# A change to a kernel

A Trainium2 kernel in raw Bass. Each change is traced through the code before it is run; then its result is given, and at the end why.

## The inputs

From the reference program:

~~~python
kernel_name = 'mk_perceiver_d1_seqx_r2_73cd9f'
~~~

The reference program's inputs, by name, type and shape:

~~~text
x: float32 [64, 32, 512]
ctx_1024: float32 [64, 257, 512]
mask_BxS2_if0: int32 [64, 257]
L0_xattn_Wk: float32 [512, 512]
L0_xattn_bk: float32 [512]
L0_xattn_Wv: float32 [512, 512]
L0_xattn_bv: float32 [512]
L0_xattn_Wq: float32 [512, 512]
L0_xattn_bq: float32 [512]
L0_xattn_Woff: float32 [80, 512]
L0_xattn_boff: float32 [80]
L0_xattn_Wo: float32 [512, 512]
L0_xattn_bo: float32 [512]
L0_attn_Wq: float32 [512, 512]
L0_attn_Wk: float32 [512, 512]
L0_attn_Wv: float32 [512, 512]
L0_attn_Wlr: float32 [512, 32]
L0_attn_Wo: float32 [512, 512]
L0_attn_conv_q: float32 [512, 4]
L0_attn_conv_k: float32 [512, 4]
L0_attn_conv_v: float32 [512, 4]
L0_attn_W_in_init: float32 [1, 4, 16, 32]
L0_attn_W_out_init: float32 [1, 4, 16, 32]
L0_ffn_gate_w: float32 [8, 512]
L0_ffn_expert_w: float32 [8, 512, 512]
~~~

## The kernel

This version passes the check below. Parts that the changes do not touch are left out, as marked.

~~~python
from contextlib import ExitStack
import numpy as np
import concourse.bass as bass
from concourse import mybir
F32 = mybir.dt.float32
I32 = mybir.dt.int32
ALU = mybir.AluOpType
ACT = mybir.ActivationFunctionType
AX = mybir.AxisListType.X
P = 128
B, L, D = 64, 32, 512
M = 257
H, HD = 16, 32
NK = 5
KC = D // P
HQ = P // HD
BG = 8
NG = B // BG
GT = BG * L
TT = GT // P
C = 16
DI = 4
E = 8
TAIL, HEAD = 8, 36
W = TAIL + HEAD
PAIRS = BG // 2
TILES = B * L // P
SLOTS = (B * L + E * (P - 1)) // P
EPS = 1e-5
NEG = -1e30
ATT_SCALE = float(HD) ** -0.5
MAGIC = 12582912.0
CI, CNEG, CBM, CHM, CCA, CMC = 0, P, 2 * P, 3 * P, 4 * P, 5 * P
CREF = CMC + M
CQ = CREF + 2 * NK
CONE = CQ + 1
CORD = CONE + 1
CTRI = CORD + E
CIOTA = CTRI + P
CROW = CIOTA + P
CN = CROW + TILES
def shape_constants():
# ... lines 43 to 52 left out
    c[:, CMC:CMC + M] = ((np.arange(M) - TAIL) % M)[None, :]
    left = -NK // 2
    c[:, CREF:CREF + 2 * NK] = np.tile(np.arange(left, NK + left), 2)[None, :]
    c[:, CQ] = p % L
# ... lines 57 to 61 left out
    c[:, CROW:CROW + TILES] = (tile // TT * P + p[:, None]) * TT + tile % TT - B * L
    return c
class Count:
    def __init__(self, sem, per=1, base=None):
        self.sem, self.per = sem, per
        self.base = (32 if per == 16 else per + 1) if base is None else base
    def at(self, i, j):
        return i * self.per + j + self.base
class Round:
    def __init__(self, i, p):
        self.i, self.p, self.r = i, p, 2 * i + p
    def next(self):
        return Round(self.i + self.p, 1 - self.p)
    def prev(self):
        return Round(self.i + self.p - 1, 1 - self.p)
def rounds(eng, n, emit, start=0):
    first, p = start // 2, start % 2
    pairs = (n - start - 1) // 2
    with eng.Fori(first, first + pairs) as i:
        emit(Round(i, p), False)
        emit(Round(i, p).next(), False)
    for r in range(start + 2 * pairs, n):
        emit(Round(r // 2, r % 2), r == n - 1)
def runs(t, ahead):
    return not isinstance(t.r, int) or t.r + ahead < NG
class Chain:
    def __init__(self, eng, count, i, settle=None):
        self.eng, self.count, self.i, self.n, self.settle = eng, count, i, 0, settle
    def link(self, instruction):
        self.n += 1
        instruction.then_inc(self.count.sem, 1)
        self.eng.wait_ge(self.count.sem, self.count.at(self.i, self.n))
        if self.settle:
            self.settle(self.eng)
    def close(self):
        assert self.n == self.count.per, (self.n, self.count.per)
def bc(ap, axis, n):
    shape = list(ap.shape)
    return ap.unsqueeze(axis).broadcast_to(shape[:axis] + [n] + shape[axis:])
# ... lines 101 to 103 left out
def layer_norm(nc, m, chain, x, h, stats, mv, rstd, var, std, tiles):
    for t in range(tiles):
        chain.link(nc.vector.bn_stats(stats[:, t, :], x[:, t, :]))
    m.settle(chain.eng)
    for t in range(tiles):
        last = nc.vector.bn_aggr(mv[:, t, :], stats[:, t, :])
    last.then_inc(var.sem, 1)
    chain.eng.wait_ge(std.sem, std.at(chain.i, 1))
    chain.link(nc.vector.reciprocal(rstd[:, 0:tiles], rstd[:, 0:tiles]))
    last = None
    for t in range(tiles):
        last = nc.vector.tensor_scalar(h[:, t, :], x[:, t, :], mv[:, t, 0:1], rstd[:, t:t + 1],
                                       ALU.subtract, ALU.mult)
    return last
LN_LINKS = TT + 1
# ... lines 119 to 138 left out
        sem, value = self.full(i, names[0])
# ... lines 140 to 145 left out
        sem, value = self.used(i, read[0])
# ... lines 147 to 152 left out
        last = max(x for x in range(len(self.names)) if x % self.banks == n)
        sem, value = self.used(i, self.names[last])
        return sem, value - self.read[self.reader[self.names[last]]].per
class Mem:
# ... lines 157 to 159 left out
    def sb(self, name, shape, dt=F32):
        return self.ctx.enter_context(self.nc.sbuf_tensor(f"{self.tag}_{name}", shape, dt))
    def ps(self, name, shape, dt=F32):
        return self.ctx.enter_context(self.nc.psum_tensor(f"{self.tag}_psum_{name}", shape, dt))
    def count(self, name, per=1, base=None):
        self.counts.append(Count(self.ctx.enter_context(self.nc.semaphore(f"{self.tag}_sem_{name}")), per, base))
        return self.counts[-1]
    def start(self, eng):
        for c in self.counts:
            if c.base:
                eng.sem_inc(c.sem, c.base)
    def settle(self, eng):
        if self.passed is None:
            self.passed = self.ctx.enter_context(self.nc.semaphore(f"{self.tag}_sem_passed"))
        eng.sem_inc(self.passed, 1)
def project_phase(nc, a, k):
    with ExitStack() as ctx:
        m = Mem(nc, ctx, "pj")
        xs = [m.sb(f"x{p}", [P, TT, D]) for p in range(2)]
        h = m.sb("h", [P, TT, D])
        hT = [m.sb(f"hT{p}", [P, KC, GT]) for p in range(2)]
        QT = [m.sb(f"QT{p}", [P, KC, GT]) for p in range(2)]
        off = m.sb("off", [P, TT, H * NK])
        stats, mv, rstd = m.sb("st", [P, TT, 6]), m.sb("mv", [P, TT, 2]), m.sb("rs", [P, TT])
        Wq, bq = m.sb("Wq", [P, KC, D]), m.sb("bq", [P, KC])
        Woff, boff = m.sb("Woff", [P, KC, H * NK]), m.sb("boff", [P, H * NK])
# ... lines 186 to 192 stand in the diff
        x_in = [m.count(f"x_in{p}", 16) for p in range(2)]
        q_out = [m.count(f"q_out{p}", 16) for p in range(2)]
        w_in, wq_in = m.count("w_in"), m.count("wq_in")
# ... lines 196 to 204 stand in the diff
        @block.sync
        def _(sp):
            def load(t):
                sp.wait_ge(h_done.sem, h_done.at(t.r - 1, 0))
                sp.dma_start(xs[t.p][:], a["x_tok"][bass.ds(t.r, 1)].rearrange("o t p d -> (o p) t d")).then_inc(x_in[t.p].sem, 16)
            load(Round(0, 0))
            sp.dma_start(k["const"][:], a["const"]).then_inc(w_in.sem, 16)
            load(Round(0, 1))
            sp.dma_start(Wq[:], a["xWq"]).then_inc(wq_in.sem, 16)
            sp.dma_start(bq[:], a["xbq"]).then_inc(wq_in.sem, 16)
            sp.dma_start(Woff[:], a["xWoff"]).then_inc(wq_in.sem, 16)
            sp.dma_start(boff[:], a["xboff"].partition_broadcast(P)).then_inc(wq_in.sem, 16)
            sp.dma_start(mask_i[:], a["mask"]).then_inc(wq_in.sem, 16)
            rounds(sp, NG, lambda t, last: load(t), 2)
            for name, w in k["weights"].items():
                src = a[name].partition_broadcast(P) if len(a[name].shape) == 1 else a[name]
                sp.dma_start(w[:], src).then_inc(w_in.sem, 16)
            sp.wait_ge(w_in.sem, w_in.at(0, 16 * (1 + len(k["weights"]))))
# ... lines 223 to 228 stand in the diff
                chain = Chain(dve, link, t.r)
# ... lines 230 to 246 stand in the diff
                pairs = bass.ds(t.r * PAIRS, PAIRS)
# ... lines 248 to 278 stand in the diff
            step = Chain(dve, plink, 0)
            step.link(nc.vector.tensor_copy(mask_f[:], mask_i[:]))
            step.link(nc.vector.tensor_scalar(mask_f[:], mask_f[:], -1.0, 1.0, ALU.mult, ALU.add))
            step.link(nc.vector.tensor_reduce(length[:], mask_f[:], AX, ALU.add))
            nc.vector.tensor_scalar_add(length[:], length[:], -1.0).then_inc(len_in.sem, 1)
            dve.wait_ge(len_ps.sem, len_ps.at(0, 1))
            step.link(nc.vector.tensor_copy(length_all[:, 0, :], ps_l[:, 0:B]))
            step.link(nc.vector.reciprocal(length_all[:, 1, :], length_all[:, 0, :]))
            for j, full in enumerate(span):
                pairs = bc(length_all[:, j, :], 2, NK).rearrange("p (u v) k -> p u v k", v=2)
# ... lines 289 to 295 stand in the diff
            nc.vector.tensor_copy(k["flag"], ps_l[0:1, 256:257]).then_inc(flag_done.sem, 1)
        @block.tensor
        def _(pe):
            def transposes(t):
                pe.wait_ge(h_done.sem, h_done.at(t.r, 1))
                pe.wait_ge(hT_done.sem, hT_done.at(t.r, 0))
                for j in range(TT):
                    for c in range(KC):
                        last = nc.tensor.transpose(ps_t[:, j, c * P:(c + 1) * P], h[:, j, c * P:(c + 1) * P], k["ident"])
                last.then_inc(tr_done.sem, 1)
            def group(t, last):
                pe.wait_ge(hT_done.sem, hT_done.at(t.r, TT))
                pe.wait_ge(qT_done.sem, qT_done.at(t.r, 0))
                for e in range(KC):
                    for c in range(KC):
                        mm = nc.tensor.matmul(ps_q[:, e, :], Wq[:, c, e * P:(e + 1) * P], hT[t.p][:, c, :],
                                              start=(c == 0), stop=(c == KC - 1))
                mm.then_inc(q_done.sem, 1)
# ... lines 314 to 320 stand in the diff
                                              start=(c == 0), stop=(c == KC - 1))
                mm.then_inc(o_done.sem, 1)
            pe.wait_ge(w_in.sem, w_in.at(0, 16))
            transposes(Round(0, 0))
            pe.wait_ge(wq_in.sem, wq_in.at(0, 5 * 16))
            pe.wait_ge(len_in.sem, len_in.at(0, 1))
            nc.tensor.matmul(ps_l[:, 0:B], length[:].broadcast_to([B, P]), k["const"][0:B, CI:CI + B],
                             start=True, stop=True).then_inc(len_ps.sem, 1)
            rounds(pe, NG, group)
            pe.wait_ge(bad_done.sem, bad_done.at(NG, 1))
            nc.tensor.matmul(ps_l[0:1, 256:257], bad[:, NG:NG + 1], k["ones"], start=True, stop=True).then_inc(bad_ps.sem, 1)
        @block.scalar
        def _(act):
            def deviation(t):
                act_deviation(nc, act, t.r, mv, rstd[:], var, std)
            def turned(t):
                act.wait_ge(tr_done.sem, tr_done.at(t.r, 1))
                act.wait_ge(q_done.sem, q_done.at(t.r - 1, 0))
                for j in range(TT):
                    nc.scalar.activation(hT[t.p][:, :, j * P:(j + 1) * P], ps_t[:, j, :].rearrange("p (c n) -> p c n", c=KC),
                                         ACT.Copy).then_inc(hT_done.sem, 1)
            def group(t, last):
                act.wait_ge(q_done.sem, q_done.at(t.r, 1))
                act.wait_ge(q_out[t.p].sem, q_out[t.p].at(t.i, 0))
                act.wait_ge(o_done.sem, o_done.at(t.r - 1, 0))
                for e in range(KC):
                    nc.scalar.activation(QT[t.p][:, e, :], ps_q[:, e, :], ACT.Identity,
                                         bias=bq[:, e:e + 1]).then_inc(qT_done.sem, 1)
                if not last:
                    turned(t.next())
                if runs(t, 2):
                    deviation(t.next().next())
                act.wait_ge(qT_done.sem, qT_done.at(t.r, KC))
                act.dma_start(a["q_scr"][bass.ds(t.r, 1)].rearrange("o p k t -> (o p) k t"), QT[t.p][:]).then_inc(q_out[t.p].sem, 16)
            deviation(Round(0, 0))
            turned(Round(0, 0))
            deviation(Round(0, 1))
            act.wait_ge(wq_in.sem, wq_in.at(0, 5 * 16))
            rounds(act, NG, group)
            for q in q_out:
                act.wait_ge(q.sem, q.at(NG // 2, 0))
class Interpolation:
    def __init__(self, m, nu, wr, ring, stride):
        self.nu, self.wr = nu, wr
        self.tent = [m.sb(f"tent{r}", [P, nu * NK, wr]) for r in range(ring)]
        self.prod = m.sb("prod", [P, nu * NK, wr])
        self.wtent = m.sb("wtent", [P, nu * NK, wr])
        self.A = m.sb("A", [P, nu, stride])
        self.s = m.sb("s", [P, nu, NK])
        self.e = m.sb("e", [P, nu, NK])
        self.top, self.tot = m.sb("top", [P, nu]), m.sb("tot", [P, nu])
    def pool_difference(self, nc, r, rows, ix):
        return nc.gpsimd.tensor_tensor(self.tent[r][:], bc(rows, 1, self.nu * NK), bc(ix, 2, self.wr), ALU.subtract)
# ... lines 374 to 377 left out
    def dve_scores(self, nc, chain, r, S):
        v = "p (u k) m -> p u k m"
        chain.link(nc.vector.tensor_tensor(self.prod[:].rearrange(v, k=NK), self.tent[r][:].rearrange(v, k=NK),
                                           bc(S, 2, NK), ALU.mult))
        chain.link(nc.vector.tensor_reduce(self.s[:].rearrange("p u k -> p (u k)"), self.prod[:], AX, ALU.add))
        chain.link(nc.vector.tensor_reduce(self.top[:], self.s[:], AX, ALU.max))
        return nc.vector.tensor_tensor(self.s[:], self.s[:], bc(self.top[:], 2, NK), ALU.subtract)
    def act_exp(self, nc):
        return nc.scalar.activation(self.e[:], self.s[:], ACT.Exp, scale=0.5 * ATT_SCALE)
    def dve_softmax(self, nc, chain):
        chain.link(nc.vector.tensor_reduce(self.tot[:], self.e[:], AX, ALU.add))
        chain.link(nc.vector.reciprocal(self.tot[:], self.tot[:]))
        return nc.vector.scalar_tensor_tensor(self.e[:], self.e[:], 0.5, bc(self.tot[:], 2, NK), ALU.mult, ALU.mult)
    def weigh(self, eng, r):
        return eng.tensor_tensor(self.wtent[:], self.tent[r][:], bc(self.e[:].rearrange("p u k -> p (u k)"), 2, self.wr),
                                 ALU.mult)
    def dve_sum(self, nc):
        return nc.vector.tensor_reduce(self.A[:, :, 0:self.wr], self.wtent[:].rearrange("p (u k) m -> p u m k", k=NK), AX, ALU.add)
    def dve_weights(self, nc, chain, r):
        chain.link(self.dve_softmax(nc, chain))
        chain.link(self.weigh(nc.vector, r))
        return self.dve_sum(nc)
    DVE_LINKS = 3 + 4
def attend_window_phase(nc, a, k):
    U = 2 * KC
    with ExitStack() as ctx:
# ... lines 404 to 408 left out
        KT, V = [m.sb(f"K{p}", [P, KC, BG, W]) for p in two], [m.sb(f"V{p}", [P, PAIRS, D]) for p in two]
# ... lines 410 to 413 left out
        ps_at, ps_av = m.ps("at", [P, KC, P]), m.ps("av", [P, 2, KC, P])
        c_in = m.count("c_in", 16)
        q_in = [m.count(f"q_in{p}", 16 * HQ) for p in two]
# ... lines 417 to 419 left out
        v_ps, v_cp = m.count("v_ps", PAIRS), m.count("v_cp", PAIRS)
        s_ps = m.count("s_ps", PAIRS)
        diff, ab, tent = m.count("diff", PAIRS), m.count("ab", PAIRS), m.count("tent", PAIRS)
        sc_done, ex_done = m.count("sc", PAIRS), m.count("ex", PAIRS)
        wt_done, wp_done = m.count("wt", PAIRS), m.count("wp", PAIRS)
        A_done, at_ps, at_cp = m.count("A", PAIRS), m.count("at_ps", PAIRS), m.count("at_cp", PAIRS)
        av_ps, av_cp = m.count("av_ps", PAIRS), m.count("av_cp", PAIRS)
        av_ps.base = 2 * PAIRS + 1
        link, xlink = m.count("link", 3), m.count("xlink", 2)
        block = ctx.enter_context(nc.Block())
        @block.sync
        def _(sp):
            def load(t, last=False):
                sp.wait_ge(cw_done.sem, cw_done.at(t.r, 0))
                sp.dma_start(craw[:], a["ctx"][bass.ds(t.r, 1), :, :, 0:W * BG].rearrange("o p c w -> (o p) c w")).then_inc(c_in.sem, 16)
# ... lines 435 to 437 left out
                for hq in range(HQ):
                    rows = slice(hq * HD, (hq + 1) * HD)
                    sp.dma_start(Qblk[t.p][rows, :, :, hq * L:(hq + 1) * L],
                                 a["q_scr"][bass.ds(t.r, 1), rows].rearrange("o p k (b q) -> (o p) k b q", q=L)
                                 ).then_inc(q_in[t.p].sem, 16)
            load(Round(0, 0))
            rounds(sp, NG, load, 1)
        @block.gpsimd
        def _(pool):
# ... lines 447 to 450 left out
            def reorder(t):
                pool.wait_ge(c_in.sem, c_in.at(t.r, 16))
                pool.wait_ge(v_ps.sem, v_ps.at(t.r - 1, 0))
                m.settle(pool)
                nc.gpsimd.tensor_copy(cw[t.p][:, :, :, 0:W], craw[:].rearrange("p c (m b) -> p c b m", b=BG)).then_inc(cw_done.sem, 1)
            def difference(t, j):
                pool.wait_ge(wp_done.sem, wp_done.at(t.r, j - 1))
                ix = k["ix"][:, bass.ds(t.r * PAIRS + j, 1)].rearrange("p u g v k -> p (u g v k)")
                ip.pool_difference(nc, j % 2, k["const"][:, CMC:CMC + W], ix).then_inc(diff.sem, 1)
            def group(t, last):
                for j in range(PAIRS):
                    pool.wait_ge(wt_done.sem, wt_done.at(t.r, j + 1))
                    pool.wait_ge(A_done.sem, A_done.at(t.r, j))
                    m.settle(pool)
                    ip.weigh(nc.gpsimd, j % 2).then_inc(wp_done.sem, 1)
                    if j + 2 < PAIRS:
                        difference(t, j + 2)
                    elif not last:
                        difference(t.next(), j + 2 - PAIRS)
                    if j == 0 and not last:
                        reorder(t.next())
            difference(Round(0, 0), 0)
            difference(Round(0, 0), 1)
            rounds(pool, NG, group)
        @block.vector
        def _(dve):
            def values(t, j):
                dve.wait_ge(v_ps.sem, v_ps.at(t.r, j + 1))
                dve.wait_ge(av_ps.sem, av_ps.at(t.r - 1, j + 1 - PAIRS))
                nc.vector.tensor_tensor(V[t.p][:, j, :], ps_kv[:, j % 2, :], bv[:], ALU.add).then_inc(v_cp.sem, 1)
            def scores(t, j):
# ... lines 482 to 484 left out
                ip.dve_scores(nc, Chain(dve, link, t.r * PAIRS + j), j % 2, S).then_inc(sc_done.sem, 1)
            def group(t, last):
                for j in range(PAIRS):
                    dve.wait_ge(ex_done.sem, ex_done.at(t.r, j + 1))
                    ip.dve_softmax(nc, Chain(dve, xlink, t.r * PAIRS + j)).then_inc(wt_done.sem, 1)
                    if j + 1 < PAIRS:
                        scores(t, j + 1)
                    elif not last:
                        scores(t.next(), 0)
                    for v in ((1, 2), (3,), (), ())[j]:
                        values(t, v)
                    if j == PAIRS - 1 and not last:
                        values(t.next(), 0)
                    dve.wait_ge(wp_done.sem, wp_done.at(t.r, j + 1))
                    dve.wait_ge(at_ps.sem, at_ps.at(t.r, j))
                    ip.dve_sum(nc).then_inc(A_done.sem, 1)
# ... lines 501 to 503 left out
            values(Round(0, 0), 0)
            scores(Round(0, 0), 0)
            rounds(dve, NG, group)
        @block.tensor
        def _(pe):
# ... lines 509 to 515 left out
            def values(t, j):
# ... lines 517 to 520 left out
                for c in range(KC):
                    rows = cw[t.p][:, c, 2 * j:2 * j + 2, :].rearrange("p b m -> p (b m)")
                    mm = nc.tensor.matmul(ps_kv[:, j % 2, :], rows, Wv[:, c, :], start=(c == 0), stop=(c == KC - 1))
                mm.then_inc(v_ps.sem, 1)
            def scores(t, j):
                if j == 0:
                    pe.wait_ge(q_in[t.p].sem, q_in[t.p].at(t.i, 16 * HQ))
# ... lines 528 to 541 left out
            def context(t, j):
# ... lines 543 to 545 left out
                for u in range(U):
                    b, g = u % 2, u // 2
                    rows = slice(b * 64, b * 64 + W)
                    mm = nc.tensor.matmul(ps_av[:, b, g, :], V[t.p][rows, j, g * P:(g + 1) * P], AT[rows, g, :],
                                          start=True, stop=True)
                mm.then_inc(av_ps.sem, 1)
            def group(t, last):
                n = t.next()
                for j in range(PAIRS):
                    turn(t, j)
                    if j + 2 < PAIRS:
                        scores(t, j + 2)
                    elif not last:
                        scores(n, j + 2 - PAIRS)
                    context(t, j)
                    if not last:
                        if j == 0:
                            pe.wait_ge(cw_done.sem, cw_done.at(n.r, 1))
                        for e in (2 * j, 2 * j + 1):
                            keys(n, e) if e < KC else values(n, e - KC)
            pe.wait_ge(zero.sem, zero.at(0, 5))
            first = Round(0, 0)
# ... lines 568 to 576 left out
            rounds(pe, NG, group)
        @block.scalar
        def _(act):
# ... lines 580 to 593 left out
            def group(t, last):
                n = t.next()
                for j in range(PAIRS):
                    if j in (1, 2) and not last:
                        keys(n, 2 * j - 2)
                        keys(n, 2 * j - 1)
                    act.wait_ge(at_ps.sem, at_ps.at(t.r, j + 1))
                    act.wait_ge(av_ps.sem, av_ps.at(t.r, j))
                    nc.scalar.activation(AT[:], ps_at[:], ACT.Copy).then_inc(at_cp.sem, 1)
                    if j + 2 < PAIRS:
                        weights(t, j + 2)
                    elif not last:
                        weights(n, j + 2 - PAIRS)
                    act.wait_ge(av_ps.sem, av_ps.at(t.r, j + 1))
                    if j == 0:
                        act.wait_ge(c_out[t.p].sem, c_out[t.p].at(t.i, 0))
                    for hq in range(HQ):
                        rows = slice(hq * HD, (hq + 1) * HD)
                        mm = nc.scalar.activation(
                            cT[t.p][rows].rearrange("p c (q b) -> p b c q", b=BG)[:, 2 * j:2 * j + 2],
                            ps_av[rows, :, :, hq * L:(hq + 1) * L], ACT.Copy)
                    mm.then_inc(av_cp.sem, 1)
                    if j + 3 < PAIRS:
                        tents(t, j + 3)
                    elif not last:
                        tents(n, j + 3 - PAIRS)
                act.wait_ge(av_cp.sem, av_cp.at(t.r, PAIRS))
                act.dma_start(a["c_scr"][bass.ds(t.r, 1)].rearrange("o p k t -> (o p) k t"), cT[t.p][:]).then_inc(c_out[t.p].sem, 16)
            for e in range(KC):
                keys(Round(0, 0), e)
            tents(Round(0, 0), 0)
            tents(Round(0, 0), 1)
            weights(Round(0, 0), 0)
            weights(Round(0, 0), 1)
            tents(Round(0, 0), 2)
            rounds(act, NG, group)
            for c in c_out:
                act.wait_ge(c.sem, c.at(NG // 2, 0))
def attend_all_phase(nc, a, k):
    MT = [(0, P), (P, P), (2 * P, M - 2 * P)]
    with ExitStack() as ctx:
        m = Mem(nc, ctx, "aa")
        craw, cb = m.sb("craw", [P, KC, M * BG]), m.sb("cb", [P, KC, M])
        Q, Qblk = m.sb("Q", [P, KC, GT]), m.sb("Qb", [P, KC, P])
        KT, V = m.sb("K", [P, KC, M]), m.sb("V", [P, len(MT), D])
        AT, cT = m.sb("AT", [P, len(MT), P]), m.sb("cT", [P, KC, GT])
        Wk, Wv, bk, bv = (k["weights"][n] for n in ("xWk", "xWv", "xbk", "xbv"))
        ip = Interpolation(m, 1, M, 1, M)
# ... lines 642 to 648 left out
        link, plink = m.count("link", KC * ip.DVE_LINKS), m.count("plink", HQ)
        block = ctx.enter_context(nc.Block())
        @block.sync
        def _(sp):
            with sp.Fori(0, NG) as i:
                sp.wait_ge(av_cp.sem, av_cp.at(i * BG, 0))
                sp.dma_start(craw[:], a["ctx"][bass.ds(i, 1)].rearrange("o p c w -> (o p) c w")).then_inc(c_in.sem, 16)
                sp.dma_start(Q[:], a["q_scr"][bass.ds(i, 1)].rearrange("o p k t -> (o p) k t")).then_inc(q_in.sem, 16)
                sp.wait_ge(av_cp.sem, av_cp.at(i * BG + BG, 0))
                sp.dma_start(a["c_scr"][bass.ds(i, 1)].rearrange("o p k t -> (o p) k t"), cT[:]).then_inc(c_out.sem, 16)
            sp.wait_ge(c_out.sem, c_out.at(NG, 0))
        @block.gpsimd
        def _(pool):
# ... lines 662 to 664 left out
            with pool.Fori(0, NG) as i:
                pool.wait_ge(q_in.sem, q_in.at(i, 16))
                m.settle(pool)
                with pool.Fori(0, PAIRS) as u:
                    for v in range(2):
                        r = i * BG + u * 2 + v
                        pool.wait_ge(s_ps.sem, s_ps.at(r, 0))
                        m.settle(pool)
                        steps = Chain(pool, plink, r, m.settle)
                        for hq in range(HQ):
                            rows = slice(hq * HD, hq * HD + HD)
                            steps.link(nc.gpsimd.tensor_copy(Qblk[rows, :, hq * L:(hq + 1) * L],
                                                             Q[rows, :, bass.ds(u * 2 * L + v * L, L)]))
                        pool.sem_inc(qb_done.sem, 1)
                        for g in range(KC):
                            pool.wait_ge(A_done.sem, A_done.at(r, g))
                            ix = k["ix"][:, bass.ds(i * PAIRS + u, 1), g, v, :].rearrange("p b k -> p (b k)")
                            ip.pool_difference(nc, 0, k["const"][:, CMC:CMC + M], ix).then_inc(diff.sem, 1)
                            pool.wait_ge(diff.sem, diff.at(r, g + 1))
        @block.vector
        def _(dve):
            with dve.Fori(0, B) as r:
                chain = Chain(dve, link, r)
                dve.wait_ge(v_ps.sem, v_ps.at(r, 1))
                for t, (_, n) in enumerate(MT):
                    last = nc.vector.tensor_tensor(V[0:n, t, :], ps[0:n, t, :], bv[0:n, :], ALU.add)
                last.then_inc(v_cp.sem, 1)
                for g in range(KC):
# ... lines 693 to 695 left out
                    ip.dve_scores(nc, chain, 0, ps[:, g:g + 1, 0:M]).then_inc(sc_done.sem, 1)
                    dve.wait_ge(ex_done.sem, ex_done.at(r, g + 1))
                    dve.wait_ge(at_ps.sem, at_ps.at(r, g))
                    ip.dve_weights(nc, chain, 0).then_inc(A_done.sem, 1)
                chain.close()
        @block.tensor
        def _(pe):
            with pe.Fori(0, B) as r:
                pe.wait_ge(cb_done.sem, cb_done.at(r, 1))
                pe.wait_ge(sc_done.sem, sc_done.at(r, 0))
                for e in range(KC):
                    for c in range(KC):
                        last = nc.tensor.matmul(ps[:, e, 0:M], Wk[:, c, e * P:(e + 1) * P], cb[:, c, :],
# ... lines 709 to 718 left out
                for g in range(KC):
                    last = nc.tensor.matmul(ps[:, g, 0:M], Qblk[:, g, :], KT[:, g, :], start=True, stop=True)
# ... lines 721 to 734 left out
        def _(act):
            with act.Fori(0, NG) as i:
                act.wait_ge(c_in.sem, c_in.at(i, 16))
                act.wait_ge(c_out.sem, c_out.at(i, 0))
                with act.Fori(0, BG) as b:
                    r = i * BG + b
                    act.wait_ge(v_ps.sem, v_ps.at(r, 0))
                    raw = craw[:].rearrange("p c (m b) -> p c m b", b=BG)[:, :, :, bass.ds(b, 1)]
# ... lines 743 to 745 left out
                    for e in range(KC):
                        last = nc.scalar.activation(KT[:, e, :], ps[:, e, 0:M], ACT.Identity, bias=bk[:, e:e + 1])
                    last.then_inc(k_cp.sem, 1)
                    for g in range(KC):
# ... lines 750 to 760 left out
                        for hq in range(HQ):
                            rows = slice(hq * HD, (hq + 1) * HD)
                            last = nc.scalar.activation(cT[rows, g, :].rearrange("p (q b) -> p q b", b=BG)[:, :, bass.ds(b, 1)],
                                                        ps_av[rows, hq * L:(hq + 1) * L].unsqueeze(2),
                                                        ACT.Copy)
                        last.then_inc(av_cp.sem, 1)
FRONT = ([("y0", "dve"), ("y1", "dve"), ("t0", "act"), ("t1", "act")]
         + [(f"q{e}", "dve") for e in range(KC)] + [("lr", "dve")] + [(f"{n}{e}", "dve") for n in "kv" for e in range(KC)])
LINKS = 2 * (2 + 4) + 2 * 4
BEGIN = [("sk0", "dve"), ("sq0", "dve"), ("vt0", "act"), ("kt0", "act"), ("si0", "dve")]
END = [("khT1", "act"), ("qhT1", "act")] + [(f"qk1{h}", "dve") for h in range(HQ)] + [("o1", "act")]
TURN = [("khT0", "act"), ("qhT0", "act")]
LEAVE = [("z0", "dve"), ("z1", "dve")]
BACK = (BEGIN + END + TURN + LEAVE + [("up", "dve")] + [(f"qk0{h}", "dve") for h in range(HQ)]
# ... lines 775 to 778 left out
def fast_phase(nc, a, k):
    S2 = 2 * KC
    FIRST, LAST, AFTER = (Round(r // 2, r % 2) for r in (0, NG - 1, NG))
    with ExitStack() as ctx:
        m = Mem(nc, ctx, "fw")
        front, back = Ring(m, "front", 4, FRONT), Ring(m, "back", 4, BACK)
        cT, xs = m.sb("cT", [P, KC, GT]), m.sb("x", [P, TT, D])
        x1 = [m.sb(f"x1{p}", [P, TT, D]) for p in range(2)]
        h, x2 = m.sb("h", [P, TT, D]), m.sb("x2", [P, TT, D])
        stats, mv, rstd = m.sb("st", [P, TT, 6]), m.sb("mv", [P, TT, 2]), m.sb("rs", [P, TT])
# ... lines 789 to 793 left out
        chunks = range(L // C)
# ... lines 795 to 797 left out
        qk = m.sb("qk", [P, HQ, KC, P])
# ... lines 799 to 802 left out
        at, atT = m.sb("at", [P, 2, KC, P]), m.sb("atT", [P, 2, KC, P])
# ... lines 804 to 808 left out
        const = k["const"]
        neg, own = const[:, CNEG:CNEG + P], const[:, CBM:CBM + BG]
        head, causal = const[:, CHM:CHM + P], const[:, CCA:CCA + P]
# ... lines 812 to 817 left out
        flink, clink, rlink = m.count("flink", LN_LINKS + 1), m.count("clink", 3 * KC * 2), m.count("rlink")
# ... lines 819 to 822 left out
        link, slink = m.count("link", LINKS), m.count("slink", 3)
        block = ctx.enter_context(nc.Block())
        @block.sync
        def _(sp):
            def load(t):
                sp.wait_ge(x1_done.sem, x1_done.at(t.r, 0))
                sp.dma_start(cT[:], a["c_scr"][bass.ds(t.r, 1)].rearrange("o p k t -> (o p) k t")).then_inc(c_in.sem, 16)
                sp.dma_start(xs[:], a["x_lb"][bass.ds(t.r, 1)].rearrange("o p t d -> (o p) t d")).then_inc(x_in.sem, 16)
            def store(t):
                sp.wait_ge(x2_done.sem, x2_done.at(t.r, 1))
                sp.dma_start(a["x2_scr"][bass.ds(t.r, 1)].rearrange("o p t d -> (o p) t d"), x2[:]).then_inc(x_out.sem, 16)
            def group(t, last):
                if not last:
                    load(t.next())
                store(t.prev())
            load(FIRST)
            load(FIRST.next())
            rounds(sp, NG, group, 1)
# ... lines 841 to 843 left out
        def _(pool):
            m.start(pool)
            def first_tokens(i):
                pool.wait_ge(hT_done.sem, hT_done.at(i, 1))
                pool.wait_ge(*front.full(i, "y0"))
                m.settle(pool)
                for c in range(KC):
                    src = bc(bc(hT[:, c, 0:BG], 1, HQ), 3, DI)
                    last = nc.gpsimd.tensor_copy(hx[:, c, :].rearrange("p (h b d) -> p h b d", h=HQ, b=BG), src)
                last.then_inc(hx_done.sem, 1)
            def keep(t):
                pool.wait_ge(x1_done.sem, x1_done.at(t.r, 1))
                pool.wait_ge(x_out.sem, x_out.at(t.r, 0))
                m.settle(pool)
                nc.gpsimd.tensor_copy(x2[:], x1[t.p][:]).then_inc(kept.sem, 1)
            def group(t, last):
                keep(t.prev())
                if not last:
                    first_tokens(t.next().r)
            first_tokens(0)
            first_tokens(1)
            rounds(pool, NG, group, 1)
            keep(LAST)
        @block.vector
        def _(dve):
            st = Chain(dve, slink, 0)
# ... lines 870 to 872 left out
            for hq in range(HQ):
                rows, cols = slice(hq * HD, (hq + 1) * HD), slice(hq * HD, (hq + 1) * HD)
                for dst, src in ((win0, wi), (wout0, wt)):
                    nc.vector.tensor_copy(dst[rows, :, cols].rearrange("p g (b d) -> p g b d", b=BG), bc(src[rows], 2, BG))
                last = nc.vector.tensor_copy(wrow0[rows, :, cols], wr[rows])
# ... lines 878 to 880 left out
            def enter(t):
                ch, x, i = Chain(dve, flink, t.r), x1[t.p], t.r
                dve.wait_ge(x_in.sem, x_in.at(i, 16))
                dve.wait_ge(kept.sem, kept.at(i - 2, 1))
                for j in range(TT):
                    dve.wait_ge(*front.full(i, f"y{j}"))
                    nc.vector.tensor_tensor(x[:, j, :], front.bank(f"y{j}"), xs[:, j, :], ALU.add).then_inc(front.read["dve"].sem, 1)
                dve.wait_ge(*front.used(i, "y1"))
                ch.link(nc.vector.tensor_tensor(x[:], x[:], bc(bo[:], 1, TT), ALU.add))
                dve.sem_inc(x1_done.sem, 1)
                layer_norm(nc, m, ch, x, h, stats, mv, rstd, var, std, TT).then_inc(h_done.sem, 1)
                ch.close()
            def convolve(t, fills):
                for fill in fills:
                    n, b = "qkv".index(fill[0]), int(fill[1])
                    y, at_ = f[t.p][fill[0]][:, b, :], n * KC + b
                    ch = Chain(dve, clink, t.r)
# ... lines 898 to 909 left out
            def rates_in(t):
                dve.wait_ge(*front.full(t.r, "lr"))
                nc.vector.tensor_scalar(lr[:], front.bank("lr")[:, 0:6 * H].rearrange("p (c n) -> p c n", c=3), 0.001, None,
                                        ALU.add).then_inc(z_done.sem, 1)
# ... lines 914 to 918 left out
            def rates_out(t):
# ... lines 920 to 922 left out
                for hq in range(HQ):
                    rows = slice(hq * HD, (hq + 1) * HD)
                    src = out[rows, 2, :].rearrange("p (g h j) -> p g h j", g=KC, h=HQ)[:, :, hq, :]
                    copy = nc.vector.tensor_copy(lrf[t.p][rows], src)
                copy.then_inc(lr_done.sem, 1)
# ... lines 928 to 936 left out
            def weights(t, ch, c):
                dve.wait_ge(e_done.sem, e_done.at(t.r, c + 1))
                rows = e[c][:].rearrange("p j (n d) -> p (j n) d", d=DI)
# ... lines 940 to 947 left out
                nc.vector.tensor_tensor(rows, rows, bc(flat, 2, DI), ALU.mult).then_inc(p_done.sem, 1)
            def causal_products(i, c):
                for h_ in range(HQ):
                    n = f"qk{c}{h_}"
                    dve.wait_ge(*back.full(i, n))
                    nc.vector.tensor_tensor(qk[:, h_], back.bank(n, KC), bc(causal, 1, KC),
                                            ALU.mult).then_inc(back.read["dve"].sem, 1)
                dve.wait_ge(*back.used(i, f"qk{c}{HQ - 1}"))
                dve.sem_inc(qk_done.sem, 1)
            def add_own_heads(i, ch, fill, j, old, new):
                dve.wait_ge(*back.full(i, fill))
                g4 = grad[:, j, :].rearrange("p (g n) -> p g n", g=KC)
                nc.vector.tensor_tensor(g4, back.bank(fill, KC), bc(head, 1, KC), ALU.mult).then_inc(back.read["dve"].sem, 1)
                dve.wait_ge(*back.used(i, fill))
                return nc.vector.tensor_tensor(new[:], old[:], g4, ALU.add)
            def masked(i, fill, j):
                dve.wait_ge(*back.full(i, fill))
                nc.vector.tensor_tensor(at[:, j], back.bank(fill, KC), bc(neg, 1, KC), ALU.add).then_inc(back.read["dve"].sem, 1)
            def maxima(i, ch, it):
                dve.wait_ge(*back.used(i, f"so{it}"))
                ch.link(nc.vector.tensor_reduce(atop[:], at[:].rearrange("p j g n -> p (j g) n"), AX, ALU.max))
                nc.vector.tensor_scalar(atop[:], atop[:], -ATT_SCALE, None, ALU.mult).then_inc(s_done.sem, 1)
            def normalise(t, ch, it):
# ... lines 971 to 977 left out
                nc.vector.tensor_tensor(by, by, bc(asum[:], 2, P), ALU.mult).then_inc(n_done.sem, 1)
# ... lines 979 to 981 left out
            def leave(t, i):
                dve.wait_ge(kept.sem, kept.at(t.r, 1))
                for j in range(TT):
                    dve.wait_ge(*back.full(i, f"z{j}"))
                    nc.vector.tensor_tensor(x2[:, j, :], back.bank(f"z{j}"), x2[:, j, :], ALU.add).then_inc(back.read["dve"].sem, 1)
                dve.wait_ge(*back.used(i, "z1"))
                dve.sem_inc(x2_done.sem, 1)
            def group(t, last, has_prev=True):
                n, i = t.next(), t.r
                ch = Chain(dve, link, i)
                ahead = (lambda *fills: None) if last else (lambda *fills: convolve(n, fills))
                exponents(i, ch, 0)
                masked(i, "si0", 0)
                dve.wait_ge(lr_done.sem, lr_done.at(i, 1))
                weights(t, ch, 0)
                if has_prev:
                    causal_products(i, 1)
                else:
                    back.skip_reads(dve, "dve", i, *END, *LEAVE)
                if not last:
                    enter(n)
                if has_prev:
                    leave(t.prev(), i)
                add_own_heads(i, ch, "up", 0, wout0, wout).then_inc(w_done.sem, 1)
                causal_products(i, 0)
                masked(i, "so0", 1)
                maxima(i, ch, 0)
                normalise(t, ch, 0)
                ahead("q0", "q1", "q2", "q3")
                step_weights(i, ch, 0)
                masked(i, "si1", 0)
                masked(i, "so1", 1)
                maxima(i, ch, 1)
                if not last:
                    rates_in(n)
                ahead("k0", "k1")
                normalise(t, ch, 1)
                if not last:
                    rates_add(n)
                ahead("k2", "k3", "v0", "v1")
                step_weights(i, ch, 1)
                ahead("v2", "v3")
                exponents(i, ch, 1)
                if not last:
                    rates_out(n)
                weights(t, ch, 1)
                ch.close()
# ... lines 1029 to 1040 left out
        def _(pe):
# ... lines 1042 to 1113 left out
            def group(t, last, has_prev=True):
# ... lines 1115 to 1176 left out
        def _(act):
            act.wait_ge(setup.sem, setup.at(0, 1))
            def take(i, fill, dst, parts=KC):
                act.wait_ge(*back.full(i, fill))
                nc.scalar.activation(dst, back.bank(fill, parts), ACT.Copy).then_inc(back.read["act"].sem, 1)
            def deviation(t):
                act_deviation(nc, act, t.r, mv, rstd[:], var, std)
            def turned(t):
# ... lines 1185 to 1187 left out
                act.wait_ge(*front.used(t.r, "t1"))
# ... lines 1189 to 1216 left out
            def group(t, last, has_prev=True):
                n, i = t.next(), t.r
                ahead = (lambda *fills: None) if last else (lambda *fills: base(n, *fills))
                take(i, "vt0", vt[0][:])
                take(i, "kt0", kt[:])
                exponentials(i, 0)
                if has_prev:
                    end(i)
                else:
                    back.skip_reads(act, "act", i, *END, *LEAVE)
                take(i, "khT0", khT[0][:])
                take(i, "qhT0", qhT[0][:])
                if not last:
                    deviation(n)
                    turned(n)
                row_exponentials(i, 0)
                ahead("q0", "q1", "q2", "q3")
                take(i, "ti0", atT[:, 0])
                take(i, "to0", atT[:, 1])
                take(i, "o0", oT[:, :, 0:P])
                ahead("k0", "k1")
                row_exponentials(i, 1)
                if not last:
                    rates_exp(n)
                ahead("k2", "k3", "v0", "v1")
                take(i, "ti1", atT[:, 0])
                take(i, "to1", atT[:, 1])
                if not last:
                    rates_ln(n)
                ahead("v2", "v3")
                take(i, "vt1", vt[1][:])
                exponentials(i, 1)
                take(i, "wo", wrow[:])
# ... lines 1250 to 1259 left out
def running_sum(nc, chain, bufs, n):
    src, dst = bufs
    step = 1
    while step < n:
        nc.vector.tensor_copy(dst[:, 0:step], src[:, 0:step])
        chain.link(nc.vector.tensor_tensor(dst[:, step:n], src[:, step:n], src[:, 0:n - step], ALU.add))
        src, dst, step = dst, src, 2 * step
# ... lines 1267 to 1271 left out
def experts_phase(nc, a, k):
    with ExitStack() as ctx:
        m = Mem(nc, ctx, "ex")
        const = k["const"]
        order, before = const[:, CORD:CORD + E], const[:, CTRI:CTRI + P]
        number, rows = const[:, CIOTA:CIOTA + P], const[:, CROW:CROW + TILES]
# ... lines 1278 to 1298 left out
        row_done, expert_done, plink = m.count("row"), m.count("expert"), m.count("plink")
# ... lines 1300 to 1312 left out
        def _(sp):
            def load(t):
                sp.wait_ge(h_done.sem, h_done.at(t.r - 1, 0))
                sp.dma_start(xs[t.p][:], a["x2_scr"][bass.ds(t.r, 1)].rearrange("o p t d -> (o p) t d")).then_inc(x_in[t.p].sem, 16)
# ... lines 1317 to 1322 left out
        def _(pool):
# ... lines 1324 to 1327 left out
            def index(t, buf, n):
                nc.gpsimd.tensor_copy(buf[:], row[:, bass.ds(t.r, 1)]).then_inc(index_done[n].sem, 1)
# ... lines 1330 to 1355 left out
        def _(dve):
            def norm(t):
                dve.wait_ge(x_in[t.p].sem, x_in[t.p].at(t.i, 16))
                dve.wait_ge(*turn.full(t.r - 2, "t1"))
                layer_norm(nc, m, Chain(dve, nlink, t.r), xs[t.p], h[t.p], stats, mv, rstd, var, std, TT).then_inc(h_done.sem, 1)
# ... lines 1361 to 1368 left out
            nc.vector.tensor_tensor(chosen[:], chosen[:], bc(best[:], 2, E), ALU.is_equal).then_inc(slot_in.sem, 1)
# ... lines 1370 to 1391 left out
            nc.vector.tensor_tensor(in_tile[:], in_tile[:], bc(rows, 2, SLOTS), ALU.mult).then_inc(slot_in.sem, 1)
            step.link(nc.vector.tensor_tensor(passed[:], bc(number[0:1, 0:SLOTS], 2, E), bc(end[0:1, :], 1, SLOTS), ALU.is_ge))
            step.link(nc.vector.tensor_reduce(expert_f[:], passed[:], AX, ALU.add))
            nc.vector.tensor_scalar(expert[:], expert_f[:], float(E - 1), None, ALU.min).then_inc(expert_done.sem, 1)
            dve.wait_ge(slot_ps.sem, slot_ps.at(0, 3))
            nc.vector.tensor_scalar(row[:], ps_s[:, 2 * P:2 * P + SLOTS], float(B * L), None, ALU.add).then_inc(row_done.sem, 1)
            def slot_norm(t):
                dve.wait_ge(g_in[t.p].sem, g_in[t.p].at(t.i, 16))
                dve.wait_ge(*gturn[t.p].full(t.i - 1, "t"))
                layer_norm(nc, m, Chain(dve, glink, t.r), xg[t.p], hg[t.p], stats, mv, rstd, gvar, gstd, 1).then_inc(gh_done.sem, 1)
            def slot_sum(t):
                dve.wait_ge(gh_done.sem, gh_done.at(t.r, 1))
                nc.vector.tensor_tensor(xh[t.p][:], xg[t.p][:, 0, :], hg[t.p][:, 0, :], ALU.add).then_inc(gx_done.sem, 1)
            def result(t):
# ... lines 1406 to 1409 left out
                nc.vector.tensor_tensor(res[t.p][:], prod[t.p].bank("y"), xh[t.p][:], ALU.add).then_inc(prod[t.p].read["dve"].sem, 1)
# ... lines 1411 to 1426 left out
        def _(pe):
# ... lines 1428 to 1434 left out
            def group(t, last):
                pe.wait_ge(*turn.used(t.r, "t1"))
                pe.wait_ge(*gate.free(t.r, "g"))
                for c in range(KC):
                    mm = nc.tensor.matmul(gate.bank("g")[0:E, 0:GT], Wg[:, c, :], hT[:, c].rearrange("p t n -> p (t n)"),
                                          start=(c == 0), stop=(c == KC - 1))
                mm.then_inc(gate.filled.sem, 1)
                if not last:
                    turned(t.next())
# ... lines 1444 to 1479 left out
        def _(act):
# ... lines 1481 to 1486 left out
            def group(t, last):
                if not last:
                    deviation(t.next())
                act.wait_ge(*gate.full(t.r, "g"))
                nc.scalar.activation(scores[:, bass.ds(t.r * TT, TT), :], gate.bank("g")[0:E, 0:GT].rearrange("p (t n) -> p t n", t=TT),
                                     ACT.Copy).then_inc(gate.read["act"].sem, 1)
                if not last:
                    turned(t.next())
# ... lines 1495 to 1507 left out
        k = {"const": m.sb("const", [P, CN]), "ix": m.sb("ix", [P, B // 2, KC, 2, NK])[:]}
# ... lines 1509 to 1562 left out
~~~

## The check

Each version is built for the chip and then run in the instruction-level simulator with its race detector on. The run must end, and the outputs must be finite and agree with the reference within bounds. A version can fail by a data race, a semaphore race, a deadlock, NaN or inf, wrong values, a read of memory that it has not written, or a refusal by the build. The simulator fills memory that was never written with NaN and refuses most reads of bytes that still belong to an earlier tile.

## Change 1, to the kernel above

~~~diff
--- before.py
+++ after.py
@@ -186,7 +186,7 @@
         mask_i, mask_f = m.sb("mi", [B, M], I32), m.sb("mf", [B, M])
         length, length_all = m.sb("len", [B, 1]), m.sb("lena", [P, 2, B])
         span = [m.sb(f"span{j}", [P, B // 2, KC, 2 * NK]) for j in range(2)]
-        t0, t1 = (m.sb(f"t{j}", [P, PAIRS * KC * 2 * NK]) for j in range(2))
+        t0 = m.sb("t0", [P, PAIRS * KC * 2 * NK])
         bad = m.sb("bad", [P, NG + 1])
         ps_t, ps_q, ps_o = m.ps("t", [P, TT, D]), m.ps("q", [P, KC, GT]), m.ps("o", [P, TT, H * NK])
         ps_l = m.ps("l", [P, 512])
@@ -196,9 +196,9 @@
         h_done = m.count("h_done")
         tr_done, hT_done = m.count("tr"), m.count("hT", TT)
         q_done, qT_done = m.count("q"), m.count("qT", KC)
-        o_done, off_done = m.count("o"), m.count("off")
-        link, olink = m.count("link", LN_LINKS), m.count("olink")
-        plink, slink = m.count("plink"), m.count("slink", 17)
+        o_done, off_added, off_done = m.count("o"), m.count("offa"), m.count("off")
+        link = m.count("link", LN_LINKS)
+        plink, slink = m.count("plink"), m.count("slink", 13)
         len_ps, len_in, bad_done, bad_ps = m.count("lps"), m.count("lin"), m.count("bd"), m.count("bp")
         flag_done, var, std = m.count("flag"), m.count("var"), m.count("std")
         block = ctx.enter_context(nc.Block())
@@ -223,6 +223,17 @@
         @block.gpsimd
         def _(pool):
             m.start(pool)
+            def by_head(t, last):
+                pool.wait_ge(off_added.sem, off_added.at(t.r, 1))
+                m.settle(pool)
+                for b in range(P // L):
+                    for hq in range(HQ):
+                        src = off[b * L:(b + 1) * L].rearrange("p t (g h k) -> p t g h k", g=KC, h=HQ)[:, :, :, hq, :]
+                        dst = k["ix"][hq * L:(hq + 1) * L, bass.ds(t.r * PAIRS, PAIRS)].rearrange(
+                            "p (t u) g v k -> p t u g v k", t=TT)[:, :, b // 2, :, b % 2]
+                        copy = nc.gpsimd.tensor_copy(dst, src)
+                copy.then_inc(off_done.sem, 1)
+            rounds(pool, NG, by_head)
         @block.vector
         def _(dve):
             def norm(t):
@@ -230,17 +241,10 @@
                 dve.wait_ge(x_in[t.p].sem, x_in[t.p].at(t.i, 16))
                 dve.wait_ge(tr_done.sem, tr_done.at(t.r, 0))
                 layer_norm(nc, m, chain, xs[t.p], h, stats, mv, rstd, var, std, TT).then_inc(h_done.sem, 1)
-            def offsets(t, chain):
+            def offsets(t):
                 dve.wait_ge(o_done.sem, o_done.at(t.r, 1))
                 dve.wait_ge(off_done.sem, off_done.at(t.r, 0))
-                chain.link(nc.vector.tensor_tensor(off[:], ps_o[:], bc(boff[:], 1, TT), ALU.add))
-                for b in range(P // L):
-                    for hq in range(HQ):
-                        src = off[b * L:(b + 1) * L].rearrange("p t (g h k) -> p t g h k", g=KC, h=HQ)[:, :, :, hq, :]
-                        dst = k["ix"][hq * L:(hq + 1) * L, bass.ds(t.r * PAIRS, PAIRS)].rearrange(
-                            "p (t u) g v k -> p t u g v k", t=TT)[:, :, b // 2, :, b % 2]
-                        last = nc.vector.tensor_copy(dst, src)
-                last.then_inc(off_done.sem, 1)
+                nc.vector.tensor_tensor(off[:], ps_o[:], bc(boff[:], 1, TT), ALU.add).then_inc(off_added.sem, 1)
             def positions(t):
                 step = Chain(dve, slink, t.r)
                 dve.wait_ge(off_done.sem, off_done.at(t.r, 1))
@@ -248,31 +252,28 @@
                 rows = k["ix"][:, pairs].rearrange("p u g v k -> p (u g) (v k)")
                 ix = k["ix"][:, pairs].rearrange("p u g v k -> p (u g v k)")
                 n_, rn = (full[:, pairs].rearrange("p u g v -> p (u g v)") for full in span)
-                step.link(nc.vector.tensor_tensor(rows, rows, bc(k["const"][:, CREF:CREF + 2 * NK], 1, PAIRS * KC), ALU.add))
-                step.link(nc.vector.tensor_scalar(ix, ix, k["const"][:, CQ:CQ + 1], None, ALU.add))
+                step.link(nc.vector.scalar_tensor_tensor(rows, bc(k["const"][:, CREF:CREF + 2 * NK], 1, PAIRS * KC),
+                                                         k["const"][:, CQ:CQ + 1], rows, ALU.add, ALU.add))
                 step.link(nc.vector.tensor_tensor(t0[:], ix, rn, ALU.mult))
                 step.link(nc.vector.tensor_scalar(t0[:], t0[:], MAGIC, None, ALU.add))
-                step.link(nc.vector.tensor_scalar(t0[:], t0[:], -MAGIC, None, ALU.add))
-                step.link(nc.vector.tensor_tensor(t0[:], t0[:], n_, ALU.mult))
+                step.link(nc.vector.scalar_tensor_tensor(t0[:], t0[:], -MAGIC, n_, ALU.add, ALU.mult))
                 step.link(nc.vector.tensor_tensor(ix, ix, t0[:], ALU.subtract))
                 step.link(nc.vector.tensor_tensor(t0[:], ix, n_, ALU.mult))
-                step.link(nc.vector.tensor_scalar(t0[:], t0[:], 0.0, None, ALU.is_lt))
-                step.link(nc.vector.tensor_tensor(t0[:], t0[:], n_, ALU.mult))
+                step.link(nc.vector.scalar_tensor_tensor(t0[:], t0[:], 0.0, n_, ALU.is_lt, ALU.mult))
                 step.link(nc.vector.tensor_tensor(ix, ix, t0[:], ALU.add))
-                step.link(nc.vector.tensor_scalar(ix, ix, 1.0 / (M - 1), 2.0, ALU.mult, ALU.mult))
-                step.link(nc.vector.tensor_scalar(ix, ix, -1.0, 1.0, ALU.add, ALU.add))
-                step.link(nc.vector.tensor_scalar(ix, ix, float(M), -1.0, ALU.mult, ALU.add))
-                step.link(nc.vector.tensor_scalar(ix, ix, 0.5, None, ALU.mult))
-                nc.vector.tensor_scalar(t0[:], ix, float(HEAD - 1), None, ALU.is_ge)
-                step.link(nc.vector.tensor_scalar(t1[:], ix, float(M - TAIL), None, ALU.is_lt))
-                step.link(nc.vector.tensor_tensor(t0[:], t0[:], t1[:], ALU.mult))
+                step.link(nc.vector.tensor_scalar(ix, ix, 2.0 / (M - 1), -1.0, ALU.mult, ALU.add))
+                step.link(nc.vector.tensor_scalar(ix, ix, 1.0, float(M), ALU.add, ALU.mult))
+                step.link(nc.vector.tensor_scalar(ix, ix, -1.0, 0.5, ALU.add, ALU.mult))
+                step.link(nc.vector.tensor_scalar(t0[:], ix, float(M - TAIL), None, ALU.is_lt))
+                step.link(nc.vector.scalar_tensor_tensor(t0[:], ix, float(HEAD - 1), t0[:], ALU.is_ge, ALU.mult))
                 step.close()
                 nc.vector.tensor_reduce(bad[:, bass.ds(t.r, 1)], t0[:], AX, ALU.max).then_inc(bad_done.sem, 1)
-            def group(t, last):
+            def group(t, last, has_prev=True):
                 if runs(t, 2):
                     norm(t.next().next())
-                offsets(t, Chain(dve, olink, t.r))
-                positions(t)
+                offsets(t)
+                if has_prev:
+                    positions(t.prev())
             norm(Round(0, 0))
             norm(Round(0, 1))
             dve.wait_ge(wq_in.sem, wq_in.at(0, 5 * 16))
@@ -289,7 +290,9 @@
                 for g in range(KC):
                     last = nc.vector.tensor_copy(full[:, :, g, :].rearrange("p u (v k) -> p u v k", v=2), pairs)
             step.link(last)
-            rounds(dve, NG, group)
+            group(Round(0, 0), False, False)
+            rounds(dve, NG, group, 1)
+            positions(Round((NG - 1) // 2, (NG - 1) % 2))
             dve.wait_ge(bad_done.sem, bad_done.at(NG, 0))
             nc.vector.tensor_reduce(bad[:, NG:NG + 1], bad[:, 0:NG], AX, ALU.max).then_inc(bad_done.sem, 1)
             dve.wait_ge(bad_ps.sem, bad_ps.at(0, 1))
@@ -314,7 +317,7 @@
                 if not last:
                     transposes(t.next())
                 pe.wait_ge(qT_done.sem, qT_done.at(t.r, KC))
-                pe.wait_ge(off_done.sem, off_done.at(t.r, 0))
+                pe.wait_ge(off_added.sem, off_added.at(t.r, 0))
                 for j in range(TT):
                     for c in range(KC):
                         mm = nc.tensor.matmul(ps_o[:, j, :], QT[t.p][:, c, j * P:(j + 1) * P], Woff[:, c, :],
~~~

### Trace

1. Hunks in order.
 - Buffer `t1` goes; `t0` stays in SBUF.
 - Semaphores: `off_added` is new, `olink` goes, `slink` falls from 17 to 13 per round.
 - Pool gains `by_head`: 16 copies from `off` to `k["ix"]` per round, run by `rounds(pool, NG, by_head)`.
 - DVE `offsets` keeps only the add of `ps_o` and `boff`, and signals `off_added`.
 - `positions` is rewritten with fused `scalar_tensor_tensor`, using `t0` only.
 - DVE `group` gains `has_prev`, and runs `positions` one round behind.
 - The DVE driver becomes `group(Round(0, 0), False, False)`, `rounds(dve, NG, group, 1)`, then `positions` of round 7.
 - PE waits on `off_added` instead of `off_done` before it writes `ps_o`.

2. Is `off_added` primed and counted right? `m.count("offa")` gives per 1 and base 2, and `m.start(pool)` raises every count by its base. Pool waits for `at(r, 1)` = r + 3, which is the value after adds 0..r. PE waits for `at(r, 0)` = r + 2, so add r - 1 has read `ps_o` before matmuls of round r overwrite it. Round 0 needs 2, the base. These counts agree.

3. Is `off` protected? DVE waits for `off_done.at(t.r, 0)` before overwriting it, which requires `by_head` of r - 1 to have signalled. `positions(t.prev())` waits for `off_done.at(r - 1, 1)`, again r + 2. `by_head(r)` writes pairs 4r..4r+3 of `ix`, while `positions(r - 1)` works on the four pairs below; they are disjoint.

4. Pool's 16 copies touch different 32-partition blocks and only the last signals. Does that completion cover the earlier copies? The Trainium skill's GPSIMD page says an instruction completes when all eight cores are done, idle cores sending a dummy request, and each core takes its own share in turn. On that account the last copy's completion follows the earlier shares. `attend_all_phase` is stricter, linking each of its row copies through `plink`. How the race detector models this is not shown, so a race stays possible here but is not established. `m.settle(pool)` follows the single wait, before the sixteen copies.

5. Does `slink` close at 13? Links: rows, product, +MAGIC, fused -MAGIC and multiply, subtract, multiply, fused is_lt, add, three affine steps, is_lt against M - TAIL, fused is_ge: 1+1+1+1+1+1+1+1+3+1+1 = 13. `step.close()` is satisfied. The new operands are SBUF tiles and one [P, 1] scalar, on VectorE; the skill's limit of one PSUM tensor input is not touched.

6. Are the values kept? The first fusion computes (ref + q) + row instead of (row + ref) + q, a rounding-level change. The affine steps are ix·2/256 - 1, then (ix + 1)·257, then (ix - 1)·0.5, the same formula as before. The mask is (ix >= 35)·(ix < 249), as before. Nothing wrong arises from the arithmetic.

7. `t0` is now read by the closing reduce of one round and rewritten in the next. After the last group, `positions(6)` and `positions(7)` run back to back on DVE; the rows link, with its wait, comes between the reduce and the next write to `t0`. VectorE is strict FIFO, and the link's increment comes from an instruction after the reduce.

8. The new loop bounds next. `rounds(dve, NG, group, 1)` with NG = 64 // 8 = 8 gives first = 0, p = 1, pairs = (8 - 1 - 1) // 2 = 3. The hardware loop is i = 0, 1, 2, emitting `Round(i, 1)` and `Round(i + 1, 0)`: r = 1, 2, then 3, 4, then 5, 6. The static remainder is range(7, 8): r = 7. Each round runs once, and `prev()` gives r - 1 in both parities: `Round(i, 1).prev()` is `Round(i, 0)`, `Round(i + 1, 0).prev()` is `Round(i, 1)`.

9. What does `group` do with the lookahead inside that loop? It says `if runs(t, 2): norm(t.next().next())`, and `runs` is `not isinstance(t.r, int) or t.r + ahead < NG`. Inside `Fori` the index is a runtime value, so `t.r` is no Python int and `runs` is true for every looped round. Under the old start of 0 the loop covered r = 0..5, so the furthest looped norm was 7, and static rounds 6 and 7 were refused. Now r = 6 is in the loop.

10. Trips by hand. Static r = 0: norm(2). Loop i = 0: r = 1 gives norm(3), r = 2 gives norm(4). i = 1: norm(5), norm(6). i = 2: r = 5 gives norm(7); r = 6, being `Round(3, 0)` at run time, gives `Round(4, 0)`, norm(8). There is no round 8.

11. Can norm(8) get past its wait? It holds `dve.wait_ge(x_in[t.p].sem, x_in[t.p].at(t.i, 16))` with p = 0 and i = 4: 4·16 + 16 + 32 = 112. The loader issues `load(Round(0, 0))`, `load(Round(0, 1))` and `rounds(sp, NG, ..., 2)`. That last call has first = 1, p = 0, pairs = (8 - 2 - 1) // 2 = 2, so r = 2..5 in the loop and 6, 7 static. Slot 0 is loaded for r = 0, 2, 4, 6: four times 16. With base 32, `x_in0` ends at 96. Nothing else printed increments it, so 96 never reaches 112.

12. Consequence: DVE stops at the head of round 6, before `offsets` of round 6. `off_added` then stays short of `at(6, 1)`, so Pool stops in `by_head(6)`, and PE waits before `ps_o` of round 7. The phase's `bad_done.at(NG, ...)` waits and the flag are never reached. ACT has no part in releasing it: its `deviation` lookahead still starts at 0 and ends at 7.

13. Ranking: the wait for 112 against 96 is certain on every schedule. The Pool completion question of step 4 would show earlier if the detector objected, but the stated completion rule speaks against it. The run is expected to hang in the projection phase, with VectorE waiting for a ninth group that is never loaded.

Verdict before the run: it deadlocks (chance of passing: 3 in 100).

### Result

The version deadlocked.

~~~text
DeadlockException: Deadlock detected!
simulate(): machine quiescent with 40 timeline(s) still parked — deadlock:
  The program has branches, so an instruction said to be still to come may never run.
  Core 0: DVE is stuck at I-8784 (FusedRegOps, just before kernel.py:106): pj_sem_x_in0 (Sem100) is 96 and must be >= 112. Everything found on this core that adds t
~~~

## Trying a fix

Step 10 found this fault, and step 11 its wait. The message, cut after "adds t", has DVE stuck with `pj_sem_x_in0` at 96 against 112, the value for norm(8). `rounds(dve, NG, group, 1)` set it off; round 6 must be emitted statically, so that `runs` refuses it.

~~~diff
--- before.py
+++ after.py
@@ -292,5 +292,6 @@
             step.link(last)
             group(Round(0, 0), False, False)
-            rounds(dve, NG, group, 1)
+            group(Round(0, 1), False)
+            rounds(dve, NG, group, 2)
             positions(Round((NG - 1) // 2, (NG - 1) % 2))
             dve.wait_ge(bad_done.sem, bad_done.at(NG, 0))
~~~

With rounds 0 and 1 static, start 2 gives two trips for rounds 2 to 5, then static 6 and 7. The furthest norm is 7, and slot 0 needs exactly 96. Positions still run once per round, so `bad_done` keeps its count. The main risk is that Pool's sixteen copies signal only on the last, and the detector may want each one counted. That leaves a pass likely but not certain. Chance of passing: 72 in 100.

The patched version passed the check.

The run confirms that two looped trips, rounds 2 to 5, end the hang; the patched version was not run on a chip. The patch cures the fault: the ninth-group wait is no longer emitted, and no wait or order is added. The offset copies on Pool, the fused steps and the one-round lag all stay. Two more rounds, 1 and 6, are emitted statically, and the hardware loop makes two trips instead of three. The forecast's doubt about Pool's sixteen copies did not come true in this check.

## Why change 1 failed

The rule is in the code: `runs` tests `t.r + ahead < NG` only where `t.r` is a Python int, so inside `Fori`, where the index is a runtime value, a lookahead of two is safe only while the last looped round is at most NG - 3 = 5.

Before the change the DVE loop began at 0 and held rounds 0 to 5, and rounds 6 and 7 were tested statically. A chip would hang too, since no further increment of that semaphore exists in the printed code; this was not run.

The trace in hindsight. The forecast was right, by the right cause; steps 9 to 11 decided it. Step 4 is false in "16 copies touch different 32-partition blocks": the 16 copies share four destination blocks and four source blocks, four copies to each. It left its question about the last copy's signal open, because the detector's model is not shown. The patched version keeps `by_head` unchanged, so the check accepts it; that pass does not settle the chip. Cores are counted from the operand's start partition, so every 32-partition copy falls on the same two cores, which take their shares in order. Step 7 misplaces one call: `positions(6)` runs at the end of the last group, as `positions(t.prev())` of round 7, and only `positions(7)` comes after it; its point about `t0` stands.

To carry over. When a software-pipelined loop's start round changes, recompute which rounds fall inside the hardware loop, because a lookahead guard that is decided in Python cannot refuse a round there where the index is a runtime value. Then compare the furthest lookahead's wait with the total the producer ever adds.
